# A change to a kernel

A Trainium2 kernel in raw Bass. Each change is traced through the code before it is run; then its result is given, and at the end why.

## The inputs

The reference program's inputs, by name, type and shape:

~~~text
L0_attn_u: float32 [4, 1024, 256]
L0_attn_Wq: float32 [256, 256]
L0_attn_bq: float32 [256]
L0_attn_Wk: float32 [256, 256]
L0_attn_bk: float32 [256]
L0_attn_Wv: float32 [256, 256]
L0_attn_bv: float32 [256]
L0_attn_ssm_k_kernel: float32 [256, 512]
L0_attn_ssm_k_D: float32 [256]
L0_attn_ssm_kernel: float32 [32, 512]
L0_attn_D: float32 [32]
L0_attn_Wo: float32 [256, 256]
L0_attn_bo: float32 [256]
L0_ffn_Wr: float32 [256, 8]
L0_ffn_W1: float32 [8, 256, 1024]
L0_ffn_W2: float32 [8, 1024, 256]
L0_c: float32 [4, 256]
L0_wmod: float32 [256, 1536]
~~~

## The kernel

This version passes the check below. Parts that the changes do not touch are left out, as marked.

~~~python
from contextlib import ExitStack, contextmanager
import numpy as np
import concourse.bass as bass
from concourse import mybir
ALU = mybir.AluOpType
ACT = mybir.ActivationFunctionType
AX = mybir.AxisListType
F32 = mybir.dt.float32
I32 = mybir.dt.int32
U32 = mybir.dt.uint32
F32R = mybir.dt.float32r
P = 128
B, L, D = 4, 1024, 256
TB = L // P
TILES = B * TB
DC = D // P
NJ = 8
HEADS = D // NJ
TAPS = 512
HALF = TAPS
FREQS = 2 * HALF
JT = FREQS // P
JR = JT // 2
JP = JT // 2
CT = HALF // P
BY_PARITY = (*range(0, CT, 2), *range(1, CT, 2))
OFFS = TAPS // P + 1
TOEP = OFFS * P
PAD = P + TAPS + P
E, F, TOPK = 8, 1024, 2
TOKENS = B * L
CAP = -(-TOKENS * TOPK * 5 // (4 * E))
SLOTS = E * CAP
FC = F // P
GROUP = 256
GT = GROUP // P
GROUPS = CAP // GROUP
PAIRS = (E - 2) // 2
FIRST, PAIR, LAST = range(GROUPS), range(GROUPS, 3 * GROUPS), range(GROUPS, 2 * GROUPS)
PIECE = 512
PIECES = 2 * DC * F // PIECE
PASSES = ((0, 0), (0, 1), (1, 0))
ROUNDS = 5
BITS = 30
MODS = 6
SA, CA, GA, SB, CB, GB = range(MODS)
EPS = 1e-5
BANK = 512
ARENA = 27648
SPLIT = 176
def constants():
# ... lines 52 to 59 left out
    return {
# ... lines 61 to 66 left out
        "digit_int": np.tile((4 ** np.arange(BITS // 2 - 1, -1, -1)[:, None] * np.arange(1, 4)).ravel().astype(np.int32), (P, 1)),
        "digit_unit": np.tile((4.0 ** np.arange(BITS // 2 - 1, -1, -1)).astype(np.float32), (P, 1)),
        "expert_id": np.tile(np.arange(E, dtype=np.float32), (P, 1)),
# ... lines 70 to 72 left out
class Chain:
    def __init__(self, eng, sem):
        self.eng, self.sem, self.base, self.n = eng, sem, 0, 0
    def link(self, instruction):
        self.n += 1
        instruction.then_inc(self.sem, 1)
        self.eng.wait_ge(self.sem, self.base + self.n)
    @contextmanager
    def loop(self, times, per):
        start = self.base + self.n
        with self.eng.Fori(0, times) as i:
            self.base, self.n = i * per + start, 0
            yield i
            assert self.n == per, (self.n, per)
        self.base, self.n = start + times * per, 0
def adaln_block(nc, u, w_qkv, b_all, k_taps, kD, ssm, sD, w_out, Wr, W1, W2, cT, wmod, K, out):
    with ExitStack() as ctx:
        def sb(name, shape, dt=F32):
            return ctx.enter_context(nc.sbuf_tensor(name, shape, dt))
        def sem(name):
            return ctx.enter_context(nc.semaphore(name))
        qkv = sb("qkv", [P, TILES, 3 * D])
        arena = sb("arena", [P, ARENA])
        arena_at = nc.sbuf_base - 4 * ARENA
        ps = ctx.enter_context(nc.psum_tensor("ps", [P, 8, BANK], F32))
        def parts(name, start, shape):
            size = int(np.prod(shape[1:]))
            return [nc.alloc_sbuf_tensor_at(f"{name}_{part}", shape, F32R, offset=arena_at + 4 * (start + size * i))
                    for i, part in enumerate(("high", "low"))]
        def region(start, size):
            return arena[:, start:start + size]
        R1, R2, FT, IT, KK0, WO0, WQ0, MA0, BI0, T0 = (
# ... lines 105 to 109 left out
        mod_row = region(MA0 + PAD, 4 * D)
        kD_row = region(MA0 + PAD + 4 * D, D)
        clamp_a = region(T0 + 3072, D)
        clamp_b = region(T0 + 3328, D)
        x_buf = [region(R1 + 2048 * i, 2048).rearrange("p (t d) -> p t d", t=TB) for i in range(2)]
        hT_buf = [region(R2 + 2048 * i, 2048).rearrange("p (c t) -> p c t", c=DC) for i in range(2)]
        wqkvT = region(WQ0, 1536).rearrange("p (c n) -> p c n", c=DC)
        woT = region(WO0, 512).rearrange("p (c n) -> p c n", c=DC)
        bias = region(BI0, 1024)
# ... lines 119 to 128 left out
        toep_raw = [region(WQ0 + TOEP * i, TOEP) for i in range(2)]
# ... lines 130 to 168 left out
        modT = sb("modT", [P, 4, DC, B])
# ... lines 170 to 188 left out
        before = sb("before", [P, 1])
# ... lines 190 to 192 left out
        mod_dram = nc.dram_tensor("mod_scratch", [B, 4 * D], F32)
        ssm_dram = nc.dram_tensor("ssm_scratch", [HEADS, PAD], F32)
        xe_dram = nc.dram_tensor("xe_scratch", [SLOTS + TOKENS, D], F32)
        ye_dram = nc.dram_tensor("ye_scratch", [SLOTS, D], F32)
        stage_done = [sem(f"stage{k}_done") for k in range(8)]
        chain_v, chain_s, chain_g = sem("vector_chain"), sem("scalar_chain"), sem("gpsimd_chain")
        consts_in, c_in, w_qkv_in, kk_in, kD_in, ssm_in, wmod_in, bias_in, dft_in, idft_in = (
            sem(n) for n in ("consts_in", "c_in", "w_qkv_in", "kk_in", "kD_in", "ssm_in", "wmod_in",
                             "bias_in", "dft_in", "idft_in"))
        eps_set, exp_c, siluT_ready, modT_psum, modT_ready, mod_psum, mod_read, mod_ready, mod_out = (
            sem(n) for n in ("eps_set", "exp_c", "siluT_ready", "modT_psum", "modT_ready", "mod_psum", "mod_read",
                             "mod_ready", "mod_out"))
        ident_in = sem("ident_in")
        kkT_ready, kk_spec_psum, ssm_ready, ssm_out = (
            sem(n) for n in ("kkT_ready",
                             "kk_spec_psum", "ssm_ready", "ssm_out"))
        kk_copied, kk_spec_ready = sem("kk_copied"), sem("kk_spec_ready")
        x_in = [sem(f"x_in{i}") for i in range(2)]
        var_ready, std_ready, x_shift_ready, h_ready, hT_psum, hT_ready, qkv_psum, qkv_ready = (
            sem(n) for n in ("var_ready", "std_ready", "x_shift_ready", "h_ready", "hT_psum", "hT_ready", "qkv_psum",
                             "qkv_ready"))
        spec_psum, spec_ready, parity_used, conv_psum, conv_ready, k_turned = (
            sem(n) for n in ("spec_psum", "spec_ready", "parity_used", "conv_psum", "conv_ready", "k_turned"))
        fold_ready = [sem(f"fold_ready{parity}") for parity in range(2)]
        toep_in = [sem(f"toep_in{i}") for i in range(2)]
# ... lines 218 to 242 left out
        def rows_of(b, lo, hi):
            return tile_view[:, :, bass.ds(b, 1), lo:hi].rearrange("p t o n -> p t (o n)")
        def mod_of(table, b, m, shape):
            return table[:, bass.ds(b, 1), m, :].to_broadcast(shape)
        ALL = [P, TB, D]
        HALF_ROW = TB // 2
        u_tiles = u.rearrange("b (t p) d -> b p t d", p=P)
        out_tiles = out.rearrange("b (t p) d -> b p t d", p=P)
        def stage_end(eng, k):
            eng.drain().then_inc(stage_done[k], 1)
            eng.wait_ge(stage_done[k], 5)
        def backwards(v):
            last = v[:, v.shape[1] - 1:v.shape[1]]
            return bass.AP(last.tensor, last.offset, [last.ap[0], [-1, v.shape[1]]])
        kv_flat = [region(R1 + 2048 * i, 2048) for i in range(2)]
        def parity_tiles(v, parity):
            return v.rearrange("p (j o) h e -> p o j h e", o=2)[:, parity]
# ... lines 260 to 262 left out
        def join_parities(engine, dst, src, part, e):
            even, odd = (parity_tiles(src[:, part, :, e], o) for o in range(2))
            mid = part.start + JR // 2
            engine.tensor_tensor(dst[:, part.start:mid, :, e], even, odd, ALU.add)
            return engine.tensor_tensor(dst[:, mid:part.stop, :, e], even, odd, ALU.subtract)
        def spectral_product(eng, engine, link, b, e, width):
# ... lines 269 to 287 left out
            for parity, op in enumerate((ALU.add, ALU.subtract)):
# ... lines 289 to 294 left out
                eng.sem_inc(fold_ready[parity], 1)
        def w_piece(q, part, piece):
            table = (w1_parts if piece < PIECES // 2 else w2_parts)[q][part]
            start = PIECE * (piece % (PIECES // 2))
            return table[:, start:start + PIECE].rearrange("p (s f) -> p s f", f=D)
        def raw_piece(q, piece):
            return w_raw[q][:, 2 * piece:2 * piece + 2]
        block = ctx.enter_context(nc.Block())
        @block.sync
        def _(sp):
            sp.dma_start(c_sb[:], cT.rearrange("(c p) b -> p c b", p=P)).then_inc(c_in, 16)
            for dc in range(DC):
                sp.dma_start(wmod_sb[dc], wmod[dc * P:(dc + 1) * P, :]).then_inc(wmod_in, 16)
            sp.dma_start(x_buf[0], u_tiles[0]).then_inc(x_in[0], 16)
            sp.dma_start(ident[:], K["ident"]).then_inc(ident_in, 16)
            sp.dma_start(kkT.rearrange("p (c o) e -> p c (o e)", o=2),
                         k_taps.rearrange("(c p o) e -> p c (o e)", p=P, o=2)).then_inc(kk_in, 16)
            sp.dma_start(dft, K["dft"].rearrange("(c p) m -> p c m", p=P)).then_inc(dft_in, 16)
            sp.dma_start(x_buf[1], u_tiles[1]).then_inc(x_in[1], 16)
            sp.dma_start(wqkvT, w_qkv.rearrange("(c p) n -> p c n", p=P)).then_inc(w_qkv_in, 16)
            sp.dma_start(bias, b_all.to_broadcast([P, 4 * D])).then_inc(bias_in, 16)
            sp.wait_ge(ssm_ready, 2)
            sp.dma_start(ssm_dram[:, :], ssm_pad[0:HEADS, :]).then_inc(ssm_out, 16)
            sp.dma_start(idft, K["idft"].rearrange("(j p) t -> p j t", p=P)).then_inc(idft_in, 16)
            for dst, name in ((sign, "sign"), (group_ones, "group_ones"),
                              (group_before, "group_before"), (digit_int, "digit_int"),
                              (digit_unit, "digit_unit"), (expert_id, "expert_id"),
                              (slot_base, "slot_base"), (trash_slot, "trash_slot")):
                sp.dma_start(dst[:], K[name]).then_inc(consts_in, 16)
            sp.dma_start(woT, w_out.rearrange("(c p) n -> p c n", p=P)).then_inc(consts_in, 16)
            sp.dma_start(wr_sb[:], Wr.rearrange("(c p) e -> p c e", p=P)).then_inc(consts_in, 16)
            for b in range(2, B):
                sp.wait_ge(hT_psum, 4 * (b - 1))
                sp.dma_start(x_buf[b % 2], u_tiles[b]).then_inc(x_in[b % 2], 16)
            sp.wait_ge(mod_ready, 1)
            sp.dma_start(mod_dram[:, :], mod_row[0:B, :]).then_inc(mod_out, 16)
            sp.wait_ge(ssm_out, 16)
            sp.wait_ge(mod_out, 16)
            sp.wait_ge(consts_in, 160)
            sp.wait_ge(idft_in, 16)
            stage_end(sp, 0)
            with sp.Fori(0, B) as b:
                for parity in range(2):
                    sp.wait_ge(conv_ready, CT * b + CT + (parity + 1) * CT // 2)
                    for half in range(2):
                        dst = tile_view[parity::2, half::2, bass.ds(b, 1), 2 * D:3 * D].rearrange("p t o n -> p t (o n)")
                        sp.dma_start(dst, k_stage[half * P // 2:(half + 1) * P // 2, parity::2]).then_inc(k_turned, 16)
            sp.wait_ge(k_turned, 64 * (B + 1))
            stage_end(sp, 1)
            for h in range(HEADS):
                if h >= 2:
                    sp.wait_ge(toep_low, h - 1)
                shifted = bass.AP(ssm_dram, h * PAD, [[1, P], [1, TOEP]])
                sp.dma_start(toep_raw[h % 2], shifted).then_inc(toep_in[h % 2], 16)
                if h == 1:
                    for b in range(B):
                        sp.dma_start(mod_d[:, b].rearrange("p m d -> p (m d)"),
                                     mod_dram[b:b + 1, :].to_broadcast([P, 4 * D])).then_inc(mod_d_in, 16)
                    sp.wait_ge(zero_set, 1)
# ... lines 354 to 368 left out
            def load_weights(e, q):
                for c in range(DC):
                    sp.dma_start(w_raw[q][:, 4 * c:4 * c + 4],
                                 w1_rows[bass.ds(e, 1), :, c].rearrange("o p s f -> (o p) s f")).then_inc(w_in[q], 16)
                sp.dma_start(w_raw[q][:, 8:16],
                             w2_rows[bass.ds(e, 1)].rearrange("o p c n -> (o p) c n")).then_inc(w_in[q], 16)
            def load_rows(n, s):
                sp.wait_ge(xeT_psum, n + 1)
                sp.dma_start(xe[s], xe_rows[bass.ds(n, 1)].rearrange("o p t d -> (o p) t d")).then_inc(xe_in[s], 16)
            def store_rows(n, s):
                sp.wait_ge(ye_ready, n + 1)
                sp.dma_start(ye_rows[bass.ds(n, 1)].rearrange("o p t d -> (o p) t d"), y_sb[s]).then_inc(ye_out[s], 16)
            def groups(pair, ks):
                for k in ks:
                    e, n = pair * 2 + k // GROUPS, pair * 2 * GROUPS + k
                    if ks is PAIR and k % GROUPS == 0:
                        sp.wait_ge(w_low, PIECES * e)
                        load_weights(e + 1, (k // GROUPS + 1) % 2)
                    if ks is FIRST and k + 2 == GROUPS:
                        sp.wait_ge(rows_out[1], 16 * TILES)
                    if ks is not LAST or k + 2 < 2 * GROUPS:
                        load_rows(n + 2, k % 2)
                    store_rows(n, k % 2)
# ... lines 392 to 401 left out
            for b in range(B):
                for half in range(2):
                    sp.wait_ge(out_ready, 2 * b + half + 1)
                    tiles = slice(half * HALF_ROW, (half + 1) * HALF_ROW)
                    sp.dma_start(out_tiles[b, :, tiles], tile_view[:, tiles, b, 0:D]).then_inc(out_stored, 16)
            sp.wait_ge(out_stored, 16 * 2 * B)
        @block.gpsimd
        def _(pool):
# ... lines 410 to 414 left out
            pool.wait_ge(ssm_in, 32)
            nc.gpsimd.tensor_tensor(ssm_pad[0:HEADS, TOEP - 1:TOEP], ssm_pad[0:HEADS, TOEP - 1:TOEP], sD_sb[:],
                                    ALU.add).then_inc(ssm_ready, 2)
            stage_end(pool, 0)
            pool.wait_ge(kk_spec_ready, 1)
            for b in range(B):
                spectral_product(pool, nc.gpsimd, chain.link, b, slice(SPLIT, D), D - SPLIT)
            stage_end(pool, 1)
            nc.gpsimd.memset(zero, 0.0).then_inc(zero_set, 1)
            with pool.Fori(0, HEADS // 2) as hh:
                for s in range(2):
                    h = hh * 2 + s
                    pool.wait_ge(toep_high, h + 1)
                    nc.gpsimd.tensor_tensor(toep_parts[s][1][:], backwards(toep_raw[s]), toep_parts[s][0][:].bitcast(F32),
                                            ALU.subtract).then_inc(toep_low, 1)
                    for g in range(4):
                        pool.wait_ge(kv_high, 4 * h + g + 1)
                        quarter = slice(512 * g, 512 * g + 512)
                        nc.gpsimd.tensor_tensor(kv_parts[s][1][:, quarter], kv_flat[s][:, quarter],
                                                kv_parts[s][0][:, quarter].bitcast(F32), ALU.subtract).then_inc(kv_low, 1)
            stage_end(pool, 2)
            def prepare_row(b):
                s = b % 2
                if b >= 2:
                    pool.wait_ge(x2_ready, b - 1)
                nc.gpsimd.tensor_tensor(wo_gated[s], woT, mod_d[:, b, 0:1, :].to_broadcast([P, DC, D]), ALU.mult).then_inc(wo_ready, 1)
                nc.gpsimd.tensor_tensor(bo_gated[s], bias[:, 3 * D:4 * D], mod_d[:, b, 0, :], ALU.mult).then_inc(wo_ready, 1)
                pool.wait_ge(wo_ready, 2 * b + 2)
                pool.wait_ge(x_again_in[s], 16 * (b // 2 + 1))
                nc.gpsimd.tensor_tensor(x_again[s], x_again[s], bo_gated[s].unsqueeze(1).to_broadcast(ALL), ALU.add).then_inc(x_ready, 1)
            pool.wait_ge(mod_d_in, 16 * B)
            prepare_row(0)
            prepare_row(1)
            def shift_rows(b):
                pool.wait_ge(scaled2, b + 1)
                h2 = rows_of(b, 2 * D, 3 * D)
                nc.gpsimd.tensor_tensor(h2, h2, mod_d[:, b, 1:2, :].to_broadcast(ALL), ALU.add).then_inc(h2_ready, 1)
            for b in range(B):
                if b + 2 < B:
# ... lines 454 to 458 left out
            def weights_low(e, q, pieces):
                for piece in pieces:
                    pool.wait_ge(w_high, PIECES * e + piece + 1)
                    nc.gpsimd.tensor_tensor(w_piece(q, 1, piece), raw_piece(q, piece), w_piece(q, 0, piece).bitcast(F32),
                                            ALU.subtract).then_inc(w_low, 1)
            for e in range(2):
                weights_low(e, e, range(PIECES))
            pool.wait_ge(xe_zeroed, 160)
            pool.wait_ge(h2_ready, B)
            for r in range(2):
                pool.wait_ge(to_slot_ready, r + 1)
                for tile in range(TILES):
                    nc.gpsimd.indirect_dma_start(
                        xe_dram[:, :], bass.IndirectOffsetOnAxis(ap=to_slot[r][:, tile:tile + 1], axis=0),
                        qkv[:, tile, 2 * D:3 * D], None).then_inc(rows_out[r], 16)
                if r == 0:
                    stage_end(pool, 4)
# ... lines 476 to 478 left out
            def gather(r, tile, source, signal):
                nc.gpsimd.indirect_dma_start(
                    qkv[:, tile, 2 * D * (1 - r):2 * D * (1 - r) + D], None, source,
                    bass.IndirectOffsetOnAxis(ap=from_slot[r][:, tile:tile + 1], axis=0)).then_inc(signal, 16)
# ... lines 483 to 495 left out
            for b in range(B):
                pool.wait_ge(low_rows_in[b], 16 * TB)
                for half in range(2):
                    pool.wait_ge(high_rows_in[b][half], 16 * HALF_ROW)
        @block.scalar
        def _(act):
            def copy(dst, src):
                return nc.scalar.activation(dst, src, ACT.Copy)
            act.wait_ge(c_in, 16)
            nc.scalar.activation(c_exp[:], c_sb[:], ACT.Exp, scale=-1.0).then_inc(exp_c, 1)
            act.wait_ge(eps_set, 1)
            def normalize_x(b):
                x = x_buf[b % 2]
                act.wait_ge(var_ready, b + 1)
                nc.scalar.activation(std[:], mean_var[:, :, 1], ACT.Sqrt, bias=eps[:]).then_inc(std_ready, 1)
                act.wait_ge(x_shift_ready, b + 1)
                for t in range(TB):
                    last = nc.scalar.activation(x[:, t, :], x[:, t, :], ACT.Identity,
                                                scale=std[:, t:t + 1], bias=shift[:, t:t + 1])
                last.then_inc(h_ready, 1)
            def h_turned(b):
                for g in range(4):
                    half, dc = g // 2, g % 2
                    act.wait_ge(hT_psum, 4 * b + g + 1)
                    nc.scalar.activation(hT_buf[b % 2][:, dc, half * BANK:(half + 1) * BANK], ps[:, g], ACT.Identity,
                                         scale=modT[:, 2, dc, b:b + 1], bias=modT[:, 0, dc, b:b + 1]).then_inc(hT_ready, 1)
            normalize_x(0)
            for half in range(2):
                act.wait_ge(kk_spec_psum, half + 1)
                nc.scalar.activation(kk_parity[:, 1024 * half:1024 * half + 1024],
                                     ps[:, 4 + 2 * half:6 + 2 * half].rearrange("p a n -> p (a n)"),
                                     ACT.Copy, scale=1.0 / HALF).then_inc(kk_copied, 1)
            act.wait_ge(modT_ready, 2)
            for b in range(B):
                h_turned(b)
                if b + 1 < B:
                    normalize_x(b + 1)
            stage_end(act, 0)
            def spec_out(b):
                for j in range(JT):
                    act.wait_ge(spec_psum, JT * b + j + 1)
                    if j == 0:
                        act.wait_ge(parity_used, 2 * b + 2)
                    copy(parity_spec[:, j].rearrange("p h e -> p (h e)"), ps[:, j % 4]).then_inc(spec_ready, 1)
            def conv_out(b):
                for i, c in enumerate(BY_PARITY):
                    act.wait_ge(conv_psum, CT * b + i + 1)
                    if i == 0:
                        act.wait_ge(k_turned, 64 * b + 64)
                    copy(k_stage[:, c::CT], ps[:, 4 + c].rearrange("p (h e) -> p h e", h=2)).then_inc(conv_ready, 1)
            spec_out(0)
            spec_out(1)
# ... lines 548 to 553 left out
            with act.Fori(0, HEADS // 2) as hh:
                for s in range(2):
                    h = hh * 2 + s
                    act.wait_ge(toep_in[s], 16 * hh + 16)
                    act.wait_ge(mix_psum, 4 * h + 1)
                    copy(toep_parts[s][0][:], backwards(toep_raw[s])).then_inc(toep_high, 1)
                    for g in range(4):
                        act.wait_ge(kv_ready, 4 * h + g + 1)
# ... lines 562 to 564 left out
            def y_turned(b):
                for g in range(4):
                    act.wait_ge(yT_psum, 4 * b + g + 1)
                    copy(yT[:, g // 2, (g % 2) * BANK:(g % 2 + 1) * BANK], ps[:, 4 + g % 2]).then_inc(yT_ready, 1)
            def normalize(b):
                act.wait_ge(var2_ready, b + 1)
                nc.scalar.activation(std[:], mean_var[:, :, 1], ACT.Sqrt, bias=eps[:]).then_inc(std2_ready, 1)
                act.wait_ge(shift_ready, b + 1)
                for t in range(TB):
                    last = nc.scalar.activation(tile_view[:, t, b, 2 * D:3 * D], tile_view[:, t, b, D:2 * D], ACT.Identity,
                                                scale=std[:, t:t + 1], bias=shift[:, t:t + 1])
                last.then_inc(norm2_ready, 1)
            def h2_turned(b):
                for g in range(4):
                    dc = g // 2
                    act.wait_ge(h2T_psum, 4 * b + g + 1)
                    nc.scalar.activation(h2T[:, dc, (g % 2) * BANK:(g % 2 + 1) * BANK], ps[:, 6 + g % 2], ACT.Identity,
                                         scale=modT[:, 3, dc, b:b + 1], bias=modT[:, 1, dc, b:b + 1]).then_inc(h2T_ready, 1)
# ... lines 583 to 594 left out
            def weights_high(e, q, pieces):
                for piece in pieces:
                    copy(w_piece(q, 0, piece), raw_piece(q, piece)).then_inc(w_high, 1)
# ... lines 598 to 601 left out
            def weight_rows(b):
                act.wait_ge(low_rows_in[b], 16 * TB)
                for t in range(TB):
                    tile = t * B + b
                    row = qkv[:, tile, 2 * D:3 * D]
                    last = nc.scalar.activation(row, row, ACT.Copy, scale=weight[0][:, tile:tile + 1])
                last.then_inc(weighted, 1)
# ... lines 609 to 632 left out
        def _(dve):
            chain = Chain(dve, chain_v)
            link = chain.link
            def tt(o, a, b_, op):
                return nc.vector.tensor_tensor(o, a, b_, op)
            def tile_stats(b, t):
                return nc.vector.bn_stats(stats[:, t, :], x_buf[b % 2][:, t, :])
            def row_stats(b):
                dve.wait_ge(x_in[b % 2], 16 * (b // 2 + 1))
                for t in range(TB):
                    last = tile_stats(b, t)
                link(last)
            def finish_stats(b):
                if b >= 1:
                    dve.wait_ge(h_ready, b)
                for t in range(TB):
                    last = nc.vector.bn_aggr(mean_var[:, t, :], stats[:, t, :])
                last.then_inc(var_ready, 1)
                dve.wait_ge(std_ready, b + 1)
                link(nc.vector.reciprocal(std[:], std[:]))
                dve.wait_ge(var_ready, b + 1)
                nc.vector.scalar_tensor_tensor(shift[:], mean_var[:, :, 0], -1.0, std[:], ALU.mult, ALU.mult).then_inc(x_shift_ready, 1)
                dve.wait_ge(x_shift_ready, b + 1)
            def qkv_out(b):
                for t in range(TB):
                    dve.wait_ge(qkv_psum, TB * b + t + 1)
                    bank = 4 + 2 * (t % 2)
                    tt(qkv[:, t * B + b, :], ps[:, bank:bank + 2].rearrange("p a n -> p (a n)")[:, 0:3 * D], bias[:, 0:3 * D],
                       ALU.add).then_inc(qkv_ready, 1)
                    if b + 2 < B:
                        if t == 0:
                            dve.wait_ge(x_in[b % 2], 16 * (b // 2 + 2))
                        last = tile_stats(b + 2, t)
                if b + 2 < B:
                    link(last)
# ... lines 668 to 680 left out
            link(nc.vector.reciprocal(c_exp[:], c_exp[:]))
            tt(siluT[:], c_sb[:], c_exp[:], ALU.mult).then_inc(siluT_ready, 1)
            dve.wait_ge(modT_psum, 1)
            nc.vector.tensor_copy(modT[:, 0:2], modT_ps[:, 0:2]).then_inc(modT_ready, 1)
            nc.vector.tensor_scalar_add(modT[:, 2:4], modT_ps[:, 2:4], 1.0).then_inc(modT_ready, 1)
            row_stats(0)
            finish_stats(0)
            dve.wait_ge(kk_in, 16)
            dve.wait_ge(kD_in, 16)
            tt(kkT[0:1, 0, :], kkT[0:1, 0, :], kD_row[0:1, :], ALU.add).then_inc(kkT_ready, 1)
            dve.wait_ge(mod_psum, 2)
            nc.vector.tensor_copy(mod_row[0:B, :], ps[0:B, 1:3].rearrange("p a n -> p (a n)")).then_inc(mod_read, 1)
            dve.wait_ge(mod_read, 1)
            row_stats(1)
            finish_stats(1)
            v = mod_row[0:B, 2 * D:3 * D]
            link(nc.vector.tensor_scalar_add(v, v, 1.0))
            for m in (GA - 2, GB - 2):
                v = mod_row[0:B, m * D:(m + 1) * D]
                link(nc.vector.tensor_scalar(clamp_b[0:B, :], v, -1.0, None, ALU.mult))
                nc.vector.tensor_scalar(clamp_a[0:B, :], v, 0.0, 2.0, ALU.is_ge, ALU.mult)
                link(tt(clamp_b[0:B, :], clamp_b[0:B, :], v, ALU.max))
                nc.vector.tensor_scalar_max(clamp_b[0:B, :], clamp_b[0:B, :], 0.25)
                link(nc.vector.tensor_scalar_add(clamp_a[0:B, :], clamp_a[0:B, :], -1.0))
                last = tt(v, clamp_a[0:B, :], clamp_b[0:B, :], ALU.mult)
                if m == GA - 2:
                    link(last)
            last.then_inc(mod_ready, 1)
            dve.wait_ge(bias_in, 16)
            for b in range(B):
                qkv_out(b)
                if b + 2 < B:
                    finish_stats(b + 2)
            stage_end(dve, 0)
            for part in (real, imag):
                last = join_parities(nc.vector, kk_view, kk_parity_view, part, slice(0, D))
            link(last)
# ... lines 718 to 721 left out
            def products(h, s):
                for g in range(4):
                    tiles = slice(8 * g, 8 * g + 8)
                    k_i = qkv[:, tiles, bass.ds(h * NJ + 2 * D, NJ)].unsqueeze(3).to_broadcast([P, 8, NJ, NJ])
                    v_j = qkv[:, tiles, bass.ds(h * NJ + D, NJ)].unsqueeze(2).to_broadcast([P, 8, NJ, NJ])
                    tt(kv_buf[s][:, tiles], k_i, v_j, ALU.mult).then_inc(kv_ready, 1)
            def gate_and_sum(h, s):
                for g in range(4):
                    tiles = slice(8 * g, 8 * g + 8)
                    q_i = qkv[:, tiles, bass.ds(h * NJ, NJ)].unsqueeze(3).to_broadcast([P, 8, NJ, NJ])
                    dve.wait_ge(mix_psum, 4 * h + g + 6)
                    tt(qy[g], ps[:, 4 * s + g].rearrange("p (t i j) -> p t i j", t=8, i=NJ), q_i,
                       ALU.mult).then_inc(mix_read, 1)
                    dve.wait_ge(mix_read, 4 * h + g + 1 + 8)
                    dve.sem_inc(waited, 1)
                    nc.vector.tensor_reduce(qkv[:, tiles, bass.ds(h * NJ, NJ)],
                                            qy[g].rearrange("p t i j -> p t j i"), AX.X, ALU.add)
# ... lines 739 to 766 left out
            def scale_rows(b):
                dve.wait_ge(h2T_psum, 4 * b + 4)
                h2 = rows_of(b, 2 * D, 3 * D)
                tt(h2, h2, mod_d[:, b, 2:3, :].to_broadcast(ALL), ALU.mult).then_inc(scaled2, 1)
            def logits_out(b):
                dve.wait_ge(logit_psum, b + 1)
                dst = logits.rearrange("p (t b) e -> p t b e", b=B)[:, :, b, :]
                nc.vector.tensor_copy(dst, ps[:, 6, 0:TB * E].rearrange("p (t e) -> p t e", t=TB)).then_inc(logit_ready, 1)
# ... lines 775 to 784 left out
            TE = [P, TILES, E]
# ... lines 786 to 810 left out
            def chunked(v, r):
                return v.rearrange("p (q r b) e -> p r q b e", r=2, b=B)[:, r]
# ... lines 813 to 865 left out
            def add_low_rows(b):
                dve.wait_ge(weighted, b + 1)
                rows, x2 = rows_of(b, 2 * D, 3 * D), rows_of(b, D, 2 * D)
                link(tt(rows, rows, mod_of(mod_d, b, 3, ALL), ALU.mult))
                link(tt(x2, x2, rows, ALU.add))
# ... lines 871 to 893 left out
            for b in range(B):
                for half in range(2):
# ... lines 896 to 903 left out
                    rows = tile_view[:, tiles, b, 0:D]
                    tt(rows, rows, tile_view[:, tiles, b, D:2 * D], ALU.add).then_inc(out_ready, 1)
        @block.tensor
        def _(pe):
# ... lines 908 to 921 left out
            def h_transposes(b):
                pe.wait_ge(h_ready, b + 1)
                for g in range(4):
                    half, dc = g // 2, g % 2
                    if b >= 1:
                        pe.wait_ge(hT_ready, 4 * (b - 1) + g + 1)
                    for t in range(4):
                        last = transpose(ps[:, g, t * P:(t + 1) * P],
                                         x_buf[b % 2][:, half * 4 + t, dc * P:(dc + 1) * P], ident[:])
                    last.then_inc(hT_psum, 1)
            def qkv_products(b, half):
                pe.wait_ge(hT_ready, 4 * b + 2 * half + 2)
                for tb in range(half * TB // 2, (half + 1) * TB // 2):
                    bank = 4 + 2 * (tb % 2)
                    if b >= 1 or tb >= 2:
                        pe.wait_ge(qkv_ready, TB * b + tb - 1)
                    elif b == 0:
                        pe.wait_ge(kk_copied, tb + 1)
                    in_order = slice(tb * P, (tb + 1) * P)
                    every_other = slice(tb // 2 * 2 * P + tb % 2, tb // 2 * 2 * P + 2 * P, 2)
                    for lo, hi, times in ((0, 512, in_order), (512, 768, every_other)):
                        for dc in range(DC):
                            last = mm(ps[:, bank + lo // BANK, 0:hi - lo], hT_buf[b % 2][:, dc, times],
                                      wqkvT[:, dc, lo:hi], start=dc == 0, stop=dc == DC - 1)
                    last.then_inc(qkv_psum, 1)
            pe.wait_ge(ident_in, 16)
            pe.wait_ge(modT_ready, 2)
            pe.wait_ge(mod_read, 1)
            pe.wait_ge(dft_in, 16)
# ... lines 951 to 956 left out
                if j % 2:
                    last.then_inc(kk_spec_psum, 1)
            h_transposes(0)
            pe.wait_ge(w_qkv_in, 16)
            for b in range(B):
                qkv_products(b, 0)
                if b + 1 < B:
# ... lines 964 to 967 left out
            def forward(b, groups=range(JT)):
                for n in groups:
                    j, parity = n // 2, n % 2
                    pe.wait_ge(spec_ready, JT * b + n + 1)
                    for c in range(parity, CT, 2):
                        halves = tile_view[:, c::CT, bass.ds(b, 1), 2 * D:3 * D].rearrange("p h o n -> p h (o n)")
                        last = mm(ps[:, n % 4].rearrange("p (h e) -> p h e", h=2), dft[:, c, j * P:(j + 1) * P], halves,
                                  start=c == parity, stop=c == CT - 2 + parity)
                    last.then_inc(spec_psum, 1)
            def inverse(b):
                for i, c in enumerate(BY_PARITY):
                    if i % 2 == 0:
                        pe.wait_ge(fold_ready[i // 2], 2 * b + 2)
                    pe.wait_ge(conv_ready, CT * b + i + 1)
                    for j in range(JP):
                        last = mm(ps[:, 4 + c], idft[:, j, c * P:(c + 1) * P], folded_prod[:, c % 2 * JP + j].rearrange("p h e -> p (h e)"),
                                  start=j == 0, stop=j == JP - 1)
                    last.then_inc(conv_psum, 1)
# ... lines 986 to 1015 left out
            def y_transposes(b):
                for g in range(4):
                    if g >= 2:
                        pe.wait_ge(yT_ready, 4 * b + g - 1)
                    for t in range(4):
                        tb = (g % 2) * 4 + t
                        last = transpose(ps[:, 4 + g % 2, t * P:(t + 1) * P],
                                         tile_view[:, tb, b, (g // 2) * P:(g // 2 + 1) * P], ident[:])
                    last.then_inc(yT_psum, 1)
            def attention_out(b):
                pe.wait_ge(yT_ready, 4 * b + 4)
                pe.wait_ge(wo_ready, 2 * b + 1)
                if b >= 1:
                    pe.wait_ge(x2_ready, b)
                for tb in range(TB):
                    for cc in range(DC):
                        last = mm(ps[:, tb // 2, (tb % 2) * D:(tb % 2 + 1) * D], yT[:, cc, tb * P:(tb + 1) * P],
                                  wo_gated[b % 2][:, cc, :], start=cc == 0, stop=cc == DC - 1)
                last.then_inc(attn_psum, 1)
            def h2_transposes(b):
                pe.wait_ge(norm2_ready, b + 1)
                if b >= 1:
                    pe.wait_ge(logit_ready, b)
                for g in range(4):
                    if g >= 2:
                        pe.wait_ge(h2T_ready, 4 * b + g - 1)
                    for t in range(4):
                        tb = (g % 2) * 4 + t
                        last = transpose(ps[:, 6 + g % 2, t * P:(t + 1) * P],
                                         tile_view[:, tb, b, 2 * D + (g // 2) * P:2 * D + (g // 2 + 1) * P], ident[:])
                    last.then_inc(h2T_psum, 1)
            def router(b):
                pe.wait_ge(h2T_ready, 4 * b + 4)
                for tb in range(TB):
                    for cc in range(DC):
                        last = mm(ps[:, 6, tb * E:(tb + 1) * E], h2T[:, cc, tb * P:(tb + 1) * P], wr_sb[:, cc, :],
                                  start=cc == 0, stop=cc == DC - 1)
                last.then_inc(logit_psum, 1)
# ... lines 1054 to 1082 left out
            def transpose_rows(count, s):
                pe.wait_ge(xe_in[s], 16 * count)
                for dc in range(DC):
                    for t in range(GT):
                        last = transpose(ps[:, 6, dc * GROUP + t * P:dc * GROUP + (t + 1) * P],
                                         xe[s][:, t, dc * P:(dc + 1) * P], ident[:])
                last.then_inc(xeT_psum, 1)
# ... lines 1090 to 1122 left out
def kernel(**inputs):
# ... lines 1124 to 1145 left out
    for name, a in laid_out.items():
        a = np.ascontiguousarray(a)
        arrays[f"in_{name}"] = a
        args.append(nc.dram_tensor(f"in_{name}", a.shape, mybir.dt.from_np(a.dtype), kind="ExternalInput").ap())
    for name, a in constants().items():
        arrays[f"const_{name}"] = a
        tables[name] = nc.dram_tensor(f"const_{name}", a.shape, mybir.dt.from_np(a.dtype), kind="ExternalInput").ap()
    out = nc.dram_tensor("out", [B, L, D], F32, kind="ExternalOutput").ap()
# ... lines 1154 to 1157 left out
~~~

## The check

Each version is built for the chip and then run in the instruction-level simulator with its race detector on. The run must end, and the outputs must be finite and agree with the reference within bounds. A version can fail by a data race, a semaphore race, a deadlock, NaN or inf, wrong values, a read of memory that it has not written, or a refusal by the build. The simulator fills memory that was never written with NaN and refuses most reads of bytes that still belong to an earlier tile. The race detector takes semaphore waits and drains, with what follows from them, as order. Queue order serves between TensorE's matmuls and transposes, except in the row-tile case below; on another engine it does not order a compute instruction's write after an earlier compute instruction's read, whatever the distance. It also counts as data races, when nothing orders them, two engines on one PSUM bank and 32-partition quadrant, reads included; two matmuls from different row tiles of one tiling mode into one bank and quadrant; and two Pool instructions in which different Q7 cores both read or both write the same 16 partitions, the cores being counted from each operand's start partition. A wait on an engine's compute instruction covers its earlier compute instructions. Most reads of SBUF or PSUM bytes last written under another tensor's name are refused, padding included.

## Change 1, to the kernel above

~~~diff
--- before.py
+++ after.py
@@ -97,8 +97,10 @@
         ps = ctx.enter_context(nc.psum_tensor("ps", [P, 8, BANK], F32))
         def parts(name, start, shape):
             size = int(np.prod(shape[1:]))
-            return [nc.alloc_sbuf_tensor_at(f"{name}_{part}", shape, F32R, offset=arena_at + 4 * (start + size * i))
-                    for i, part in enumerate(("high", "low"))]
+            return parts_at(name, (start, start + size), shape)
+        def parts_at(name, starts, shape):
+            return [nc.alloc_sbuf_tensor_at(f"{name}_{part}", shape, F32R, offset=arena_at + 4 * start)
+                    for start, part in zip(starts, ("high", "low"))]
         def region(start, size):
             return arena[:, start:start + size]
         R1, R2, FT, IT, KK0, WO0, WQ0, MA0, BI0, T0 = (
@@ -112,7 +114,10 @@
         clamp_a = region(T0 + 3072, D)
         clamp_b = region(T0 + 3328, D)
         x_buf = [region(R1 + 2048 * i, 2048).rearrange("p (t d) -> p t d", t=TB) for i in range(2)]
-        hT_buf = [region(R2 + 2048 * i, 2048).rearrange("p (c t) -> p c t", c=DC) for i in range(2)]
+        h_full = [region(T0 + BANK * i, BANK) for i in range(2)]
+        hT_parts = [parts_at(f"hT{i}", (R2 + 2048 * i, (FT, IT)[i] + 2048), [P, DC, L]) for i in range(2)]
+        wqkv_parts = [parts_at("wqkv0", (KK0, KK0 + 1536), [P, 3 * D]),
+                      parts_at("wqkv1", (KK0 + 768, MA0), [P, 3 * D])]
         wqkvT = region(WQ0, 1536).rearrange("p (c n) -> p c n", c=DC)
         woT = region(WO0, 512).rearrange("p (c n) -> p c n", c=DC)
         bias = region(BI0, 1024)
@@ -202,14 +207,16 @@
         eps_set, exp_c, siluT_ready, modT_psum, modT_ready, mod_psum, mod_read, mod_ready, mod_out = (
             sem(n) for n in ("eps_set", "exp_c", "siluT_ready", "modT_psum", "modT_ready", "mod_psum", "mod_read",
                              "mod_ready", "mod_out"))
-        ident_in = sem("ident_in")
+        ident_in, wo_in = sem("ident_in"), sem("wo_in")
         kkT_ready, kk_spec_psum, ssm_ready, ssm_out = (
             sem(n) for n in ("kkT_ready",
                              "kk_spec_psum", "ssm_ready", "ssm_out"))
         kk_copied, kk_spec_ready = sem("kk_copied"), sem("kk_spec_ready")
         x_in = [sem(f"x_in{i}") for i in range(2)]
-        var_ready, std_ready, x_shift_ready, h_ready, hT_psum, hT_ready, qkv_psum, qkv_ready = (
-            sem(n) for n in ("var_ready", "std_ready", "x_shift_ready", "h_ready", "hT_psum", "hT_ready", "qkv_psum",
+        w_qkv_high, w_qkv_low, h_full_ready, hT_low = (
+            sem(n) for n in ("w_qkv_high", "w_qkv_low", "h_full_ready", "hT_low"))
+        var_ready, std_ready, x_shift_ready, h_ready, hT_psum, hT_high, qkv_psum, qkv_ready = (
+            sem(n) for n in ("var_ready", "std_ready", "x_shift_ready", "h_ready", "hT_psum", "hT_high", "qkv_psum",
                              "qkv_ready"))
         spec_psum, spec_ready, parity_used, conv_psum, conv_ready, k_turned = (
             sem(n) for n in ("spec_psum", "spec_ready", "parity_used", "conv_psum", "conv_ready", "k_turned"))
@@ -321,7 +328,6 @@
                               (digit_unit, "digit_unit"), (expert_id, "expert_id"),
                               (slot_base, "slot_base"), (trash_slot, "trash_slot")):
                 sp.dma_start(dst[:], K[name]).then_inc(consts_in, 16)
-            sp.dma_start(woT, w_out.rearrange("(c p) n -> p c n", p=P)).then_inc(consts_in, 16)
             sp.dma_start(wr_sb[:], Wr.rearrange("(c p) e -> p c e", p=P)).then_inc(consts_in, 16)
             for b in range(2, B):
                 sp.wait_ge(hT_psum, 4 * (b - 1))
@@ -330,23 +336,29 @@
             sp.dma_start(mod_dram[:, :], mod_row[0:B, :]).then_inc(mod_out, 16)
             sp.wait_ge(ssm_out, 16)
             sp.wait_ge(mod_out, 16)
-            sp.wait_ge(consts_in, 160)
+            sp.wait_ge(consts_in, 16 * 9)
             sp.wait_ge(idft_in, 16)
             stage_end(sp, 0)
+            def load_toeplitz(h):
+                shifted = bass.AP(ssm_dram, h * PAD, [[1, P], [1, TOEP]])
+                sp.dma_start(toep_raw[h % 2], shifted).then_inc(toep_in[h % 2], 16)
             with sp.Fori(0, B) as b:
                 for parity in range(2):
                     sp.wait_ge(conv_ready, CT * b + CT + (parity + 1) * CT // 2)
                     for half in range(2):
                         dst = tile_view[parity::2, half::2, bass.ds(b, 1), 2 * D:3 * D].rearrange("p t o n -> p t (o n)")
                         sp.dma_start(dst, k_stage[half * P // 2:(half + 1) * P // 2, parity::2]).then_inc(k_turned, 16)
+            sp.wait_ge(parity_used, 2 * B + 2)
+            load_toeplitz(0)
+            load_toeplitz(1)
             sp.wait_ge(k_turned, 64 * (B + 1))
             stage_end(sp, 1)
             for h in range(HEADS):
                 if h >= 2:
                     sp.wait_ge(toep_low, h - 1)
-                shifted = bass.AP(ssm_dram, h * PAD, [[1, P], [1, TOEP]])
-                sp.dma_start(toep_raw[h % 2], shifted).then_inc(toep_in[h % 2], 16)
+                    load_toeplitz(h)
                 if h == 1:
+                    sp.dma_start(woT, w_out.rearrange("(c p) n -> p c n", p=P)).then_inc(wo_in, 16)
                     for b in range(B):
                         sp.dma_start(mod_d[:, b].rearrange("p m d -> p (m d)"),
                                      mod_dram[b:b + 1, :].to_broadcast([P, 4 * D])).then_inc(mod_d_in, 16)
@@ -415,6 +427,17 @@
             pool.wait_ge(ssm_in, 32)
             nc.gpsimd.tensor_tensor(ssm_pad[0:HEADS, TOEP - 1:TOEP], ssm_pad[0:HEADS, TOEP - 1:TOEP], sD_sb[:],
                                     ALU.add).then_inc(ssm_ready, 2)
+            for dc in range(DC):
+                pool.wait_ge(w_qkv_high, dc + 1)
+                if dc == 1:
+                    pool.wait_ge(ssm_out, 16)
+                nc.gpsimd.tensor_tensor(wqkv_parts[dc][1][:], wqkvT[:, dc], wqkv_parts[dc][0][:].bitcast(F32),
+                                        ALU.subtract).then_inc(w_qkv_low, 1)
+            for b in range(B):
+                for g in range(4):
+                    high, low = (hT_parts[b % 2][a][:, g % 2, g // 2 * BANK:(g // 2 + 1) * BANK] for a in range(2))
+                    pool.wait_ge(hT_high, 4 * b + g + 1)
+                    nc.gpsimd.tensor_tensor(low, h_full[g % 2], high.bitcast(F32), ALU.subtract).then_inc(hT_low, 1)
             stage_end(pool, 0)
             pool.wait_ge(kk_spec_ready, 1)
             for b in range(B):
@@ -443,6 +466,7 @@
                 pool.wait_ge(x_again_in[s], 16 * (b // 2 + 1))
                 nc.gpsimd.tensor_tensor(x_again[s], x_again[s], bo_gated[s].unsqueeze(1).to_broadcast(ALL), ALU.add).then_inc(x_ready, 1)
             pool.wait_ge(mod_d_in, 16 * B)
+            pool.wait_ge(wo_in, 16)
             prepare_row(0)
             prepare_row(1)
             def shift_rows(b):
@@ -513,21 +537,22 @@
                     last = nc.scalar.activation(x[:, t, :], x[:, t, :], ACT.Identity,
                                                 scale=std[:, t:t + 1], bias=shift[:, t:t + 1])
                 last.then_inc(h_ready, 1)
-            def h_turned(b):
+            def h_high(b):
                 for g in range(4):
                     half, dc = g // 2, g % 2
-                    act.wait_ge(hT_psum, 4 * b + g + 1)
-                    nc.scalar.activation(hT_buf[b % 2][:, dc, half * BANK:(half + 1) * BANK], ps[:, g], ACT.Identity,
-                                         scale=modT[:, 2, dc, b:b + 1], bias=modT[:, 0, dc, b:b + 1]).then_inc(hT_ready, 1)
+                    act.wait_ge(h_full_ready, 4 * b + g + 1)
+                    copy(hT_parts[b % 2][0][:, dc, half * BANK:(half + 1) * BANK], h_full[g % 2]).then_inc(hT_high, 1)
             normalize_x(0)
+            act.wait_ge(w_qkv_in, 16)
+            for dc in range(DC):
+                copy(wqkv_parts[dc][0][:], wqkvT[:, dc]).then_inc(w_qkv_high, 1)
             for half in range(2):
                 act.wait_ge(kk_spec_psum, half + 1)
                 nc.scalar.activation(kk_parity[:, 1024 * half:1024 * half + 1024],
                                      ps[:, 4 + 2 * half:6 + 2 * half].rearrange("p a n -> p (a n)"),
                                      ACT.Copy, scale=1.0 / HALF).then_inc(kk_copied, 1)
-            act.wait_ge(modT_ready, 2)
-            for b in range(B):
-                h_turned(b)
+            for b in range(B):
+                h_high(b)
                 if b + 1 < B:
                     normalize_x(b + 1)
             stage_end(act, 0)
@@ -653,8 +678,28 @@
                 dve.wait_ge(var_ready, b + 1)
                 nc.vector.scalar_tensor_tensor(shift[:], mean_var[:, :, 0], -1.0, std[:], ALU.mult, ALU.mult).then_inc(x_shift_ready, 1)
                 dve.wait_ge(x_shift_ready, b + 1)
+            def h_rows(b):
+                for g in range(4):
+                    dc = g % 2
+                    dve.wait_ge(hT_psum, 4 * b + g + 1)
+                    if 4 * b + g >= 2:
+                        dve.wait_ge(hT_low, 4 * b + g - 1)
+                    nc.vector.tensor_scalar(h_full[g % 2], ps[:, g], modT[:, 2, dc, b:b + 1], modT[:, 0, dc, b:b + 1],
+                                            ALU.mult, ALU.add).then_inc(h_full_ready, 1)
+            def clamp(m):
+                v = mod_row[0:B, m * D:(m + 1) * D]
+                link(nc.vector.tensor_scalar(clamp_b[0:B, :], v, -1.0, None, ALU.mult))
+                nc.vector.tensor_scalar(clamp_a[0:B, :], v, 0.0, 2.0, ALU.is_ge, ALU.mult)
+                link(tt(clamp_b[0:B, :], clamp_b[0:B, :], v, ALU.max))
+                nc.vector.tensor_scalar_max(clamp_b[0:B, :], clamp_b[0:B, :], 0.25)
+                link(nc.vector.tensor_scalar_add(clamp_a[0:B, :], clamp_a[0:B, :], -1.0))
+                link(tt(v, clamp_a[0:B, :], clamp_b[0:B, :], ALU.mult))
             def qkv_out(b):
                 for t in range(TB):
+                    if t == TB // 4 and b >= 2:
+                        clamp((GA - 2, GB - 2)[b - 2])
+                    if t == TB // 2 and b + 1 < B:
+                        h_rows(b + 1)
                     dve.wait_ge(qkv_psum, TB * b + t + 1)
                     bank = 4 + 2 * (t % 2)
                     tt(qkv[:, t * B + b, :], ps[:, bank:bank + 2].rearrange("p a n -> p (a n)")[:, 0:3 * D], bias[:, 0:3 * D],
@@ -693,24 +738,15 @@
             dve.wait_ge(mod_read, 1)
             row_stats(1)
             finish_stats(1)
+            h_rows(0)
             v = mod_row[0:B, 2 * D:3 * D]
             link(nc.vector.tensor_scalar_add(v, v, 1.0))
-            for m in (GA - 2, GB - 2):
-                v = mod_row[0:B, m * D:(m + 1) * D]
-                link(nc.vector.tensor_scalar(clamp_b[0:B, :], v, -1.0, None, ALU.mult))
-                nc.vector.tensor_scalar(clamp_a[0:B, :], v, 0.0, 2.0, ALU.is_ge, ALU.mult)
-                link(tt(clamp_b[0:B, :], clamp_b[0:B, :], v, ALU.max))
-                nc.vector.tensor_scalar_max(clamp_b[0:B, :], clamp_b[0:B, :], 0.25)
-                link(nc.vector.tensor_scalar_add(clamp_a[0:B, :], clamp_a[0:B, :], -1.0))
-                last = tt(v, clamp_a[0:B, :], clamp_b[0:B, :], ALU.mult)
-                if m == GA - 2:
-                    link(last)
-            last.then_inc(mod_ready, 1)
             dve.wait_ge(bias_in, 16)
             for b in range(B):
                 qkv_out(b)
                 if b + 2 < B:
                     finish_stats(b + 2)
+            dve.sem_inc(mod_ready, 1)
             stage_end(dve, 0)
             for part in (real, imag):
                 last = join_parities(nc.vector, kk_view, kk_parity_view, part, slice(0, D))
@@ -924,13 +960,13 @@
                 for g in range(4):
                     half, dc = g // 2, g % 2
                     if b >= 1:
-                        pe.wait_ge(hT_ready, 4 * (b - 1) + g + 1)
+                        pe.wait_ge(h_full_ready, 4 * (b - 1) + g + 1)
                     for t in range(4):
                         last = transpose(ps[:, g, t * P:(t + 1) * P],
                                          x_buf[b % 2][:, half * 4 + t, dc * P:(dc + 1) * P], ident[:])
                     last.then_inc(hT_psum, 1)
             def qkv_products(b, half):
-                pe.wait_ge(hT_ready, 4 * b + 2 * half + 2)
+                pe.wait_ge(hT_low, 4 * b + 2 * half + 2)
                 for tb in range(half * TB // 2, (half + 1) * TB // 2):
                     bank = 4 + 2 * (tb % 2)
                     if b >= 1 or tb >= 2:
@@ -941,8 +977,9 @@
                     every_other = slice(tb // 2 * 2 * P + tb % 2, tb // 2 * 2 * P + 2 * P, 2)
                     for lo, hi, times in ((0, 512, in_order), (512, 768, every_other)):
                         for dc in range(DC):
-                            last = mm(ps[:, bank + lo // BANK, 0:hi - lo], hT_buf[b % 2][:, dc, times],
-                                      wqkvT[:, dc, lo:hi], start=dc == 0, stop=dc == DC - 1)
+                            for i, (a, x) in enumerate(PASSES):
+                                last = mm(ps[:, bank + lo // BANK, 0:hi - lo], hT_parts[b % 2][a][:, dc, times],
+                                          wqkv_parts[dc][x][:, lo:hi], start=dc == 0 and i == 0, stop=dc == DC - 1 and i == 2)
                     last.then_inc(qkv_psum, 1)
             pe.wait_ge(ident_in, 16)
             pe.wait_ge(modT_ready, 2)
@@ -957,7 +994,7 @@
                 if j % 2:
                     last.then_inc(kk_spec_psum, 1)
             h_transposes(0)
-            pe.wait_ge(w_qkv_in, 16)
+            pe.wait_ge(w_qkv_low, 2)
             for b in range(B):
                 qkv_products(b, 0)
                 if b + 1 < B:
~~~

### Trace

1. Hunks in order.
 - `parts` now calls `parts_at`, which takes two explicit arena starts.
 - `hT_buf` goes. New names are `h_full[0..1]` (T0, 512 each), `hT_parts` (F32R high at R2+2048i, low at FT+2048 and IT+2048) and `wqkv_parts` (KK0, KK0+1536; KK0+768, MA0).
 - Semaphores: new `wo_in`, `w_qkv_high`, `w_qkv_low`, `h_full_ready`, `hT_low`; `hT_ready` becomes `hT_high`.
 - SP: the `woT` load moves to stage 2 under `wo_in`; `consts_in` falls to 144; Toeplitz loads 0 and 1 move before the end of stage 1.
 - Pool: low parts of the weight and of hT are subtracted in stage 0; it waits `wo_in` before `prepare_row(0)`.
 - ACT: `h_turned` becomes `h_high`; two weight copies follow `normalize_x(0)`; the `modT_ready` wait is dropped.
 - DVE: new `h_rows` and `clamp`; clamps move into `qkv_out(2)` and `qkv_out(3)`; `h_rows(0)` follows `finish_stats(1)`; `mod_ready` comes from `sem_inc`.
 - PE: transposes wait `h_full_ready`; QKV products run three passes and wait `hT_low` and `w_qkv_low`.

2. `parts_at` addresses. `parts` passes `(start, start + size)`, and `parts_at` places each at `arena_at + 4 * start`. The old offsets were `start + size * i` for i = 0, 1, so existing tables are unchanged. `wqkv0` takes KK0..KK0+768 and KK0+1536..+2304; `wqkv1` takes KK0+768..+1536 and MA0..MA0+768. These four do not overlap if the bases are apart. `PAD` is 128+512+128 = 768, so MA0..MA0+768 ends where `mod_row` begins. The base values and the homes of `kkT` and `kk_parity` are left out, so overlap with KK0 cannot be settled on the page.

3. `consts_in`. The loop loads eight tables and `wr_sb` adds one, so 9 × 16 = 144 matches `16 * 9`. Before, `woT` made ten and 160. `woT` now signals `wo_in`, and Pool waits 16 before `prepare_row(0)`. The count closes.

4. Toeplitz loads. Loads 0 and 1 are issued once before `stage_end(sp, 1)`; the loop issues h >= 2 under `toep_low >= h - 1`. Each `toep_in[s]` still gets one 16 per head, and ACT waits `16 * hh + 16`. `wqkvT` shares WQ0, but its stage 0 readers end before the barrier. The `parity_used` total of 2B+2 depends on `spectral_product`, partly left out.

5. Operands of the new instructions. `h_rows` has DVE read `ps[:, g]` with two `[P, 1]` scalars from `modT`, both F32, and write SBUF: one PSUM tensor input, which the Trainium skill's PSUM page permits. Pool's subtractions touch only SBUF. The PE passes write one bank each, at most 512 columns, with `start` only on the first of six and `stop` only on the last. No legality fault appears.

6. `h_full` reuse. Slot g % 2; DVE before write n waits `hT_low >= n - 1` for n >= 2, so write 2 waits for the Pool's first subtraction, which read slot 0. Pool's subtraction n follows `hT_high >= n + 1`, which is ACT's read of the same slot. Both readers are therefore covered. PE bank reuse waits `h_full_ready >= 4(b-1)+g+1`, the DVE read of bank g. This closes.

7. Now the first trip across engines. Does each engine reach the producer that another awaits? DVE's printed order is `row_stats(0)`, `finish_stats(0)`, the `kkT` add, the `mod_row` copy, `row_stats(1)`, `finish_stats(1)`, `h_rows(0)`. ACT's order is `normalize_x(0)`, two weight copies, two `kk_parity` copies, then `h_high(0)`, `normalize_x(1)`, `h_high(1)`, and so on.
 - `finish_stats(0)` raises `var_ready` to 1 and waits `std_ready >= 1`. ACT's `normalize_x(0)` supplies it without any new wait. `x_shift_ready` becomes 1 and `h_ready` becomes 1. This trip completes.
 - ACT's weight copies wait `w_qkv_in >= 16`, which SP loads with no wait on ACT. The `kk_parity` copies wait for `kk_spec_psum`, whose PE producers come after `mod_read` and other early signals, with a few lines left out.
 - PE then runs `h_transposes(0)` with `h_ready >= 1`, and `hT_psum` rises to 4.

8. ACT then enters `h_high(0)`: `act.wait_ge(h_full_ready, 4 * b + g + 1)`, value 1. The only increment of `h_full_ready` is in `h_rows`: `ALU.mult, ALU.add).then_inc(h_full_ready, 1)`. Its calls are `h_rows(0)` after `finish_stats(1)` and `h_rows(b + 1)` inside `qkv_out`, later still. So ACT needs DVE to pass `finish_stats(1)`.

9. DVE in `finish_stats(1)`: `dve.wait_ge(h_ready, 1)` is met; the `bn_aggr` run raises `var_ready` to 2; then `dve.wait_ge(std_ready, b + 1)` asks for 2. `std_ready` is raised only in `normalize_x`, by `ACT.Sqrt, bias=eps[:]).then_inc(std_ready, 1)`, once per call. The later `normalize` raises `std2_ready`, a different semaphore. The second `normalize_x` call is `normalize_x(b + 1)` with b = 0, placed after `h_high(0)`.

10. Could ACT issue that Sqrt ahead of its wait? The wait stands earlier in ACT's own stream, and the Trainium skill's PSUM page gives the ScalarE queue as strict FIFO. It cannot. Could left-out lines hold another increment? The omitted stretches are unchanged text, and `h_full_ready` is a new name, so none of them can raise it. `std_ready` at 1 came from `normalize_x(0)`; the old order fixes one increment per batch, since the old `finish_stats` used the same counts. So the cycle is closed: DVE holds at `std_ready >= 2`, ACT at `h_full_ready >= 1`.

11. Why the old order did not close this cycle: `h_turned(0)` waited `hT_psum` and `modT_ready`, neither produced by DVE after `finish_stats(1)`, so ACT reached `normalize_x(1)`. The change put a DVE product between them. Pool then stalls at `hT_high`, PE at `hT_low >= 2`, and SP at later stage work.

12. Remaining places. `dve.sem_inc(mod_ready, 1)` follows linked clamps, so SP's read of `mod_row` is ordered. The clamp at t = 2 of b = 2 and 3 covers both gates; `GA - 2` and `GB - 2` are 0 and 3, and the +1.0 link covers m = 2, as before. These lie beyond the stall.

13. Weighing. The wait cycle between `finish_stats(1)` on DVE and `h_high(0)` on ACT is met on every schedule in the first batch. The one competing doubt is a KK0 overlap with early `kk` buffers, which rests on lines left out; the placement waits in step 2's hunk look laid out for MA0 and WO0. A hang is expected.

Verdict before the run: it deadlocks (chance of passing: 2 in 100).

### Result

The version deadlocked.

~~~text
DeadlockException: Deadlock detected!
simulate(): machine quiescent with 30 timeline(s) still parked — deadlock:
  core 0 I-105: parked on SemWait { wait: SyncWait { sync_type: semaphore, id: 148, ant_name: Some("hT_psum"), wait_mode: sem_ge_imm, wait_value: Some(8), wait_reg: None }, receive_overhead_ns: 0 }
  core 0 I-1294: parked on SemWait { wait: SyncWait { sync_type: semaphore, id: 142, ant_name: Some("h_full_ready"), wait_mode: sem_ge_imm, wait_value: Some(1), wait_reg: None }, receive_overhead_ns: 8 }
  core 0 I-2126: parked on SemWait { wait: SyncWait { sync_type: semaphore, id: 145, ant_name: Some("std_ready"), wait_mode: sem_ge_imm, wait_value: Some(2), wait_reg: None }, receive_overhead_ns: 7 }
[cut]
~~~

## Trying a fix

Steps 8 to 10 found this cycle: I-1294 is ACT in `h_high(0)` at `h_full_ready` 1, I-2126 is DVE in `finish_stats(1)` at `std_ready` 2. I-105, at `hT_psum` 8, is SP's load for b = 3. The repair must issue `h_rows(0)` before `finish_stats(1)`.

~~~diff
--- before.py
+++ after.py
@@ -738,6 +738,6 @@
             dve.wait_ge(mod_read, 1)
             row_stats(1)
+            h_rows(0)
             finish_stats(1)
-            h_rows(0)
             v = mod_row[0:B, 2 * D:3 * D]
             link(nc.vector.tensor_scalar_add(v, v, 1.0))
~~~

`h_rows(0)` needs only the first transposes and, from g = 2, Pool's subtractions, which ACT feeds from `h_high(0)`; ACT then reaches `normalize_x(1)` and raises `std_ready` to 2. Later batches already run `h_rows(b + 1)` before `finish_stats(b + 2)`. No count changes. The risk is a fault that the hang hid: an overlap at KK0, T0, FT + 2048 or IT + 2048, whose bases and early users are left out, or the `parity_used` total. Chance of passing: 82 in 100.

The patched version passed the check.

The run confirms that the cycle is gone and that no overlap, count or order beyond it fails the check; the patched version was not run on a chip. The patch cures the fault: it only swaps two DVE calls and adds no wait. It gives up starting `finish_stats(1)` ahead of the transposes and of the Pool subtractions that `h_rows(0)` waits for. The "must" of the try is too strict: the cycle can also be broken in ACT's call order, by issuing `normalize_x(1)` before `h_high(0)` for the first batch alone.

## Why change 1 failed

The deciding rule comes from the code: each engine meets its waits in its own order, so a signal placed behind a wait cannot help to satisfy that wait. Before the change, ACT's `h_turned(0)` waited only for `hT_psum` and `modT_ready`, neither of which needs DVE to pass `finish_stats(1)`. A chip would hang too: the Trainium skill's page on debugging hangs names an unsatisfiable set of semaphore waits as a cause.

The trace in hindsight. The forecast was right, and steps 8 to 10 decided it. Step 12 is right on the clamps: with `range(MODS)`, `GA` is 2 and `GB` is 5, which gives 0 and 3, and `TB // 4` is 2. Step 11 is false in "SP at later stage work": SP halts in stage 0, at `sp.wait_ge(hT_psum, 4 * (b - 1))` with b = 3. Step 13 is false in placing waits in step 2's hunk: that hunk adds none, and `pool.wait_ge(ssm_out, 16)` stands in Pool's. These slips do not touch the cycle. Steps 2 and 4 rested on left-out lines (arena bases, `parity_used`), and so did the overlap doubt of step 13; the patched version keeps the same placements and the same count, and its check raised nothing there.

To carry over. When a stage of work moves from one engine to another, list for each engine the waits that precede its next signal in its own order, and check that the new producer does not first wait for something the consumer issues only after it.
